# A change to a kernel

A Trainium2 kernel in raw Bass. Each change is traced through the code before it is run; then its result is given, and at the end why.

## The inputs

From the reference program:

~~~python
kernel_name = 'mk_xattn_ffn_d4_seqx_r8_0bc476'
~~~

The reference program's inputs, by name, type and shape:

~~~text
x: float32 [8, 128, 512]
ctx_4096: float32 [8, 128, 512]
mask_BxSxS2_bk0: bool [8, 128, 128]
mask_Bx1x4096_ff1: float32 [8, 1, 512]
mask_1x1xSxS2_ff0: float32 [1, 1, 128, 128]
L0_xattn_position_bias: float32 [32, 128, 128]
L0_xattn_ln_weight: float32 [512]
L0_xattn_w_q: float32 [4096, 512]
L0_xattn_w_k: float32 [4096, 512]
L0_xattn_w_v: float32 [4096, 512]
L0_xattn_w_out: float32 [512, 4096]
L0_ffn_w1: float32 [1376, 512]
L0_ffn_w3: float32 [1376, 512]
L0_ffn_w2: float32 [512, 1376]
L0_ffn_lora_A1: float32 [16, 512]
L0_ffn_lora_B1: float32 [1376, 16]
L0_ffn_lora_A3: float32 [16, 512]
L0_ffn_lora_B3: float32 [1376, 16]
L0_ffn_lora_A2: float32 [16, 1376]
L0_ffn_lora_B2: float32 [512, 16]
L1_xattn_Wq: float32 [64, 128]
L1_xattn_bq: float32 [64]
L1_xattn_Wk: float32 [64, 128]
L1_xattn_bk: float32 [64]
L1_xattn_Wv: float32 [64, 128]
L1_xattn_bv: float32 [64]
L1_xattn_Wo: float32 [128, 64]
L1_xattn_bo: float32 [128]
L1_ffn_c1_w: float32 [16, 512]
L1_ffn_c2_w: float32 [1792, 16]
L1_ffn_w1: float32 [1792, 512]
L1_ffn_w2t: float32 [1792, 512]
L2_xattn_Wq: float32 [4096, 512]
L2_xattn_Wk: float32 [1024, 512]
L2_xattn_Wv: float32 [1024, 512]
L2_xattn_Wo: float32 [512, 4096]
L2_xattn_q_norm_w: float32 [128]
L2_xattn_k_norm_w: float32 [128]
L2_ffn_W_base: float32 [512, 512]
L2_ffn_b_base: float32 [512]
L2_ffn_W_router: float32 [8, 512]
L2_ffn_A: float32 [8, 16, 512]
L2_ffn_B: float32 [8, 512, 16]
L3_xattn_Wq: float32 [512, 4096]
L3_xattn_bq: float32 [4096]
L3_xattn_Wkv: float32 [512, 2048]
L3_xattn_bkv: float32 [2048]
L3_xattn_Wo: float32 [4096, 512]
L3_xattn_bo: float32 [512]
L3_ffn_inter_w: float32 [512, 2048]
L3_ffn_inter_b: float32 [2048]
L3_ffn_output_w: float32 [2048, 512]
L3_ffn_output_b: float32 [512]
~~~

## The kernel

This version passes the check below. Parts that the changes do not touch are left out, as marked.

~~~python
from contextlib import ExitStack
import numpy as np
import concourse.bass as bass
from concourse import mybir
F32 = mybir.dt.float32
F32R = mybir.dt.float32r
I32 = mybir.dt.int32
U8 = mybir.dt.uint8
ALU = mybir.AluOpType
ACT = mybir.ActivationFunctionType
AX = mybir.AxisListType
P = 128
B = 8
S = 128
D = 512
DC = D // P
T = B * S
HALF = T // 2
BH = B // 2
# ... lines 20 to 30 left out
C_HEADS = 256
# ... lines 32 to 35 left out
C_COUNT = 363
# ... lines 37 to 39 left out
def wait(engine, semaphore, value):
    if isinstance(value, int) and value <= 0:
        return
    engine.wait_ge(semaphore, value)
# ... lines 44 to 46 left out
        self.before = before
        self.after = dict(before)
# ... lines 49 to 52 left out
    def wait(self, engine, name, n):
        if isinstance(n, int) and n <= 0:
            return
        engine.wait_ge(self.semaphores[name], n + self.before.get(name, 0))
class Attention:
    def __init__(self, layer, stage, semaphores, before):
# ... lines 59 to 62 left out
        self.normed = layer == 2
# ... lines 64 to 67 left out
        self.ring = 4 if self.own_kv else 5
# ... lines 69 to 83 left out
        for i in range(self.ring):
            totals["landed", i] = 16 * self.tiles // self.ring * NG
# ... lines 86 to 97 left out
    def block(self, n):
        return [t for t in self.order if not (isinstance(n, int) and n == NG - 1 and t[1])]
    def place(self, g, j, what):
# ... lines 101 to 103 left out
        at = self.block(g - ahead if isinstance(g, int) else None).index((what, ahead, j))
# ... lines 105 to 108 left out
    def slot(self, g, j, what):
        per, at = self.place(g, j, what)
        return at % self.ring
    def landing(self, g, j, what):
        per, at = self.place(g, j, what)
        return (per // self.ring) * g + (at // self.ring + 1)
# ... lines 115 to 123 left out
    def turn(self, g, j, what):
# ... lines 125 to 128 left out
        elif self.normed:
# ... lines 130 to 137 left out
class FeedForward:
    def __init__(self, name, stage, kind, chunks, semaphores, before, small=(), row=None):
        self.name, self.stage, self.kind, self.chunks, self.row = name, stage, kind, chunks, row
        self.low_rank = kind != "gelu"
        self.what = ["in", "in2", "out"] if kind == "silu" else ["in", "out"]
        self.ring = 2 * len(self.what)
# ... lines 144 to 147 left out
        totals = dict(split=nt, high_w=nt, pre_landed=16 * pre, pre_split=2 * pre, small_landed=16 * len(small),
                      sfull=silu + pick, tfull=pick, made=halves, high=halves, low=halves, outfull=outs, added=outs,
# ... lines 150 to 155 left out
        for i in range(self.ring):
            totals["landed", i] = 16 * len(range(i, nt, self.ring))
        self.small = small
        self.events = Events(semaphores, before, totals)
    NAMES = ("split high_w pre_landed pre_split small_landed sfull tfull made high low outfull added lowfull low2 "
             "low2_low low_low a_high a_split bmax equal weighed fmax picked").split() + [
                 (n, i) for n in ("pfull", "pfree") for i in range(2)] + [("landed", i) for i in range(6)]
    def tile(self, g, j, k):
        return len(self.what) * (GH * g + j) + k
    def out_batches(self, g, j):
        if isinstance(g, int) and g == 0 and j < 2:
            return []
        if self.kind == "pick":
            return list(range(BH)) if j % 2 == 0 else list(range(BH, B))
        return list(range(B)) if j % 2 == 0 else []
# ... lines 171 to 177 stand in the diff
        for i in range(2):
            found[n, i] = sem(f"L1_{n}{i}")
    return found
def mixture(sem):
    names = ("a_landed w_landed b_landed a_split w_split a_high w_high full copied route routed expd weighted "
             "turned high outfull added").split()
    return {n: sem(f"M2_{n}") for n in names}
def build(nc, ins, out):
    with ExitStack() as ctx:
        def sb(name, shape, dt=F32):
            return ctx.enter_context(nc.sbuf_tensor(name, shape, dt))
        def bank(name):
            return ctx.enter_context(nc.psum_tensor(name, [P, 512], F32))
        def sem(name):
            return ctx.enter_context(nc.semaphore(name))
        x = sb("x", [P, B, D])
        ctxT = sb("ctxT", [P, 2, DC, T], F32R)
        with nc.sbuf_tensor("spread1", [P, 8 * T], F32) as spread1:
            pass
        xnT = sb("xnT", [P, 2, DC, T], F32R)
        with nc.sbuf_tensor("stacks1", [P, 6 * T], F32R) as stacks1:
            pass
        acts = sb("acts", [P, 4, 2, T], F32R)
        w_in = sb("w_in", [P, 2, 2, D], F32R)
        w_kv = sb("w_kv", [P, 2, 2, D], F32R)
        w_out = sb("w_out", [P, 4, 2, D], F32R)
        sq = sb("sq", [P, T])
        ring = sb("ring", [P, 6, D])
# ... lines 206 to 213 left out
        brow = sb("brow", [P, D])
        consts = sb("consts", [P, C_COUNT])
# ... lines 216 to 219 left out
        moments = sb("moments", [P, B, 2])
        rstd = sb("rstd", [P, B])
# ... lines 222 to 233 left out
        with nc.sbuf_tensor("tail1", [P, T], F32) as tail1:
            pass
        low_in = sb("low_in", [P, T], F32R)
        with nc.sbuf_tensor("factors1", [P, 22 * P], F32) as factors1:
            pass
        low_b = sb("low_b", [P, 2, 11 * P], F32R)
        with nc.sbuf_tensor("w_kv2", [P, 2, 2, D], F32R) as w_kv2:
            pass
        with nc.sbuf_tensor("low_a2", [P, 11 * 96], F32R) as low_a2, nc.sbuf_tensor("low_b2", [96, D], F32R) as low_b2:
# ... lines 243 to 246 left out
        ident = consts[:, C_IDENT:C_IDENT + P]
        ones = consts[:, C_ONES:C_ONES + P]
        zeros512 = consts[:, C_ZERO:C_ZERO + 1].broadcast_to([P, 512])
# ... lines 250 to 256 left out
        mask_landed = sem("mask_landed")
# ... lines 258 to 260 left out
        mask_made = sem("mask_made")
        b_landed, b_high, b_split = sem("b_landed"), sem("b_high"), sem("b_split")
        kqn_made = sem("kqn_made")
        ln_stats, ln_moments, ln_shifted, ln_newton, ln_rstd, ln_normed, ln_full, ln_high, ln_low, ln_rms, ln_kept = (
            sem(f"ln_{n}") for n in "stats moments shifted newton rstd normed full high low rms kept".split())
# ... lines 266 to 279 left out
        F3 = FeedForward("F3", 7, "gelu", 16, ffn_sems, F1.events.after, row=2)
# ... lines 281 to 288 left out
        F0.before, F1.before, LA[2].before, F3.before = (last_uses(A) for A in (LA[0], F0, F1, LA[3]))
# ... lines 290 to 292 left out
        def pe_matmuls(pe, bank_ap, w_ap, rhs, chunks=DC, first=True, last=True):
            for c in range(chunks):
                for n, (a, b) in enumerate(PASSES):
                    mm = pe.matmul(bank_ap, w_ap(a, c), rhs(b, c), start=first and c == 0 and n == 0,
# ... lines 297 to 301 left out
        def pe_out(pe, b, slots, last=True):
            for n, s in enumerate(slots):
                mm = pe_matmuls(pe, outp[b % 2][:, :], lambda a, c: acts[:, s, a, b * S:(b + 1) * S],
# ... lines 305 to 307 left out
        def dve_rsqrt(dve, y, arg, tmp, shifted, newton, calls):
# ... lines 309 to 314 left out
            for n in range(3):
                dve.scalar_tensor_tensor(tmp, y, -0.5, y, ALU.mult, ALU.mult).then_inc(newton, 1)
                dve.wait_ge(newton, base + (3 * n + 1))
                dve.tensor_tensor(tmp, tmp, arg, ALU.mult).then_inc(newton, 1)
                dve.wait_ge(newton, base + (3 * n + 2))
                dve.scalar_tensor_tensor(y, tmp, 1.5, y, ALU.add, ALU.mult).then_inc(newton, 1)
                dve.wait_ge(newton, base + (3 * n + 3))
        probs = (tbuf, pbuf)
        normed = [tbuf[:, 0, :], tbuf[:, 1, :], pbuf[:, 0, :], pbuf[:, 1, :]]
# ... lines 324 to 329 left out
        def dve_ln_stats(dve, n, b):
# ... lines 331 to 334 left out
            dve.bn_aggr(moments[:, b, :], stats[:, b, :]).then_inc(ln_moments, 1)
        def dve_ln_rstd(dve, n, half):
            cols = slice(half * BH, half * BH + BH)
            dve.wait_ge(ln_moments, 8 * n + half * BH + BH)
            dve.tensor_scalar(nw_v[:, cols], moments[:, cols, 1], EPS, None, ALU.add).then_inc(ln_rstd, 1)
# ... lines 340 to 342 left out
            if n == 0:
                dve.scalar_tensor_tensor(rrms[:, cols], rstd[:, cols], 1.0, rstd[:, cols], ALU.mult,
                                         ALU.mult).then_inc(ln_rms, 1)
# ... lines 346 to 352 left out
        def dve_ln_norm(dve, n, b):
# ... lines 354 to 357 left out
            norm = dve.tensor_scalar(out_ap, x[:, b, :], moments[:, b, 0:1], rstd[:, b:b + 1], ALU.subtract, ALU.mult)
# ... lines 359 to 366 left out
        def pe_ln_turn(pe, n, b):
# ... lines 368 to 371 left out
            for c in range(DC):
                mm = pe.transpose(ln_banks[b % 4][:, c * P:(c + 1) * P], normed[b % 4][:, c * P:(c + 1) * P], ident)
# ... lines 374 to 410 left out
        def take_low_part(dve, A, half):
            A.events.wait(dve, ("pfree", half), 1)
            cols = slice(half * HALF, (half + 1) * HALF)
# ... lines 414 to 609 left out
        def attention_pe(pe, A):
# ... lines 611 to 615 left out
            def turn_values(g, j, half):
# ... lines 617 to 621 left out
                for b in range(BH):
                    mm = pe.transpose(turn[:, b * P:(b + 1) * P], vT[:, (half * BH + b) * S:(half * BH + b + 1) * S], ident)
                mm.then_inc(m["tfull"], 1)
            def turn_for_sums(g, j, what, taken):
                c = rms_call(g, j, what)
                src = kraw if what == "k" else qT
                for half in range(2):
# ... lines 629 to 632 left out
                    for b in range(BH):
                        t = slice((half * BH + b) * S, (half * BH + b + 1) * S)
                        mm = pe.transpose(proj[half][:, b * P:(b + 1) * P], src[:, t], ident)
                    mm.then_inc(m["qturned"], 1)
            def spread(g, j, g2, half):
# ... lines 638 to 640 left out
                for b in range(half * BH, (half + 1) * BH):
                    mm = pe.matmul(turn[:, (b % BH) * P:(b % BH + 1) * P], ones, diagonals[:, b * P:(b + 1) * P],
# ... lines 643 to 652 left out
            def scores(g, j):
                for half in range(2):
# ... lines 655 to 660 left out
                    for b in range(BH):
                        t = slice((half * BH + b) * S, (half * BH + b + 1) * S)
                        mm = pe.matmul(score[half][:, b * P:(b + 1) * P], qT[:, t], kT[:, t], start=True, stop=True)
                    mm.then_inc(m["sfull"], 1)
            def step(g, j):
# ... lines 666 to 677 left out
                for half in range(2):
# ... lines 679 to 681 left out
                    for b in range(BH):
                        mm = pe.transpose(turn[:, b * P:(b + 1) * P], probs[j % 2][:, half, b * P:(b + 1) * P], ident)
# ... lines 684 to 687 left out
                    for b in range(BH):
                        mm = pe.matmul(heado[:, b * P:(b + 1) * P], v[:, (half * BH + b) * S:(half * BH + b + 1) * S],
# ... lines 690 to 828 left out
        def attention_dve(dve, A):
# ... lines 830 to 861 left out
            def normalise(g, j, half):
                u = 2 * (GH * g + j) + half
                m.wait(dve, "exps", u + 1)
                dve.reciprocal(rinv[:, half, 0:BH], rowsum[:, half, 0:BH]).then_inc(m["rinv"], 1)
                m.wait(dve, "rinv", u + 1)
                if A.layer == 0:
                    dve.tensor_tensor(rinv[:, half, 0:BH], rinv[:, half, 0:BH], live[:, half * BH:(half + 1) * BH],
                                      ALU.mult).then_inc(m["rlive"], 1)
                    m.wait(dve, "rlive", u + 1)
                pb = probs[j % 2][:, half, :].rearrange("p (b k) -> p b k", b=BH)
                dve.tensor_tensor(pb, pb, rinv[:, half, 0:BH].unsqueeze(2).broadcast_to([P, BH, S]), ALU.mult)\
                   .then_inc(m["pready"], 1)
# ... lines 874 to 884 left out
            def norm_keys(g, j, g2, half):
                cols = slice(half * HALF, (half + 1) * HALF)
# ... lines 887 to 894 left out
            def step(g, j):
# ... lines 896 to 908 left out
                for half in range(2):
# ... lines 910 to 912 left out
                    cols = slice(half * HALF, (half + 1) * HALF)
# ... lines 914 to 992 left out
        def ffn_pool_first(pool, A):
# ... lines 994 to 1002 left out
            if A.kind == "silu":
                m.wait(pool, "small_landed", 32)
                a2 = low_a2[:, :].rearrange("p (c k r) -> p c k r", c=11, k=6)
                for k in range(6):
                    one = pool.tensor_tensor(a2[:, :, k, :], a2_raw.rearrange("p (c r) -> p c r", c=11),
# ... lines 1008 to 1011 left out
                for k in (1, 3, 5):
                    one = pool.tensor_tensor(a2[:, :, k, :], a2_raw.rearrange("p (c r) -> p c r", c=11),
# ... lines 1014 to 1033 left out
        def ffn_pe(pe, A):
# ... lines 1035 to 1037 left out
            def second_low(g, j):
                c = GH * g + j
                for half in range(2):
# ... lines 1041 to 1043 left out
                    for k in range(2):
                        mm = pe.matmul(ln_banks[half][0:96, :], low_a2[:, c * 96:(c + 1) * 96],
# ... lines 1046 to 1048 left out
            def out_product(p, slots, bs, last):
# ... lines 1050 to 1052 left out
                for b in bs:
                    m.wait(pe, "added", B * p + (b - 1))
                    more = last and A.kind == "silu"
                    mm = pe_out(pe, b, slots, last=not more)
                    if more:
# ... lines 1058 to 1060 left out
                        mm = pe.matmul(outp[b % 2][:, :], low_in[0:96, b * S:(b + 1) * S], low_b2[:, :], start=False, stop=True)
                    mm.then_inc(m["outfull"], 1)
            def chunks(g, js):
                for j in js:
                    c = GH * g + j
                    first = isinstance(c, int) and c == 0
                    if A.kind == "pick":
                        for half in range(2):
                            if half == 0:
                                m.wait(pe, "equal", 2 * c)
                            for b in range(BH):
                                t = half * BH + b
                                mm = pe.matmul(score[half][:, b * P:(b + 1) * P], low[0:16, t * S:(t + 1) * S],
# ... lines 1074 to 1076 left out
                    for half in range(2):
# ... lines 1078 to 1081 left out
                        mm = pe_matmuls(pe, proj[half][:, :], lambda a, k: w_in[:, j % 2, a, k * P:(k + 1) * P],
                                        lambda b, k: xnT[:, b, k, half * HALF:(half + 1) * HALF], last=A.kind != "silu")
                        if A.kind == "silu":
                            mm = pe.matmul(proj[half][:, :], low_b[:, 0, c * P:(c + 1) * P], low_in[:, half * HALF:(half + 1) * HALF],
# ... lines 1086 to 1100 left out
                    if A.kind == "pick":
                        for half in range(2):
                            m.wait(pe, "made", 2 * c + half - 1)
                            m.wait(pe, "picked", 2 * c + half + 1)
                            for b in range(BH):
                                mm = pe.transpose(ln_banks[half][:, b * P:(b + 1) * P], ptbuf[:, half, b * P:(b + 1) * P],
# ... lines 1107 to 1126 left out
        def ffn_act_high(act, A, g, j, what):
# ... lines 1128 to 1147 left out
            m.wait(act, ("landed", r), 16 * ((GH * len(A.what) // A.ring) * g + ((len(A.what) * j + k) // A.ring + 1)))
            act.activation(dst[:, 0, :], ring[:, r, :], ACT.Copy).then_inc(m["high_w"], 1)
# ... lines 1150 to 1153 left out
        def ffn_act(act, A):
            m = A.events
            pre = int(A.low_rank)
            def chunks(g, js):
                for j in js:
# ... lines 1159 to 1162 left out
                    for half in range(2):
                        m.wait(act, ("pfull", half), c + pre + 1)
                        if A.kind == "gelu":
# ... lines 1166 to 1168 left out
                            a.then_inc(m["made"], 1)
                            continue
                        m.wait(act, "made", 2 * c + half - 1)
# ... lines 1172 to 1175 left out
                    for half in range(2):
                        m.wait(act, "made", 2 * c + half + 1)
# ... lines 1178 to 1192 left out
        def ffn_dve(dve, A):
# ... lines 1194 to 1198 left out
            def low_part(c, j, half):
                m.wait(dve, "high", 2 * c + half + 1)
                cols = slice(half * HALF, (half + 1) * HALF)
# ... lines 1202 to 1221 left out
            def chunks(g, js):
                for j in js:
# ... lines 1224 to 1227 left out
                    if A.kind == "silu":
                        for half in range(2):
# ... lines 1230 to 1233 left out
                            dve.tensor_tensor(pbuf[:, half, :], score[half][:, :], tbuf[:, half, :], ALU.mult)\
                               .then_inc(m["made"], 1)
                    if A.kind == "pick":
# ... lines 1237 to 1239 left out
                        for half in range(2):
# ... lines 1241 to 1244 left out
                            dve.tensor_tensor(pbuf[:, half, :], ln_banks[half][:, :], tbuf[:, half, :], ALU.mult)\
                               .then_inc(m["made"], 1)
# ... lines 1247 to 1253 left out
            if A.row is not None:
                add_row(dve, A.row)
# ... lines 1256 to 1260 left out
            for half in range(2 if A.kind == "silu" else 0):
                m.wait(dve, "low2", half + 1)
                cols = slice(half * HALF, (half + 1) * HALF)
                dve.scalar_tensor_tensor(low_in[64:96, cols], ln_banks[half][64:96, :], 2.0,
                                         low_in[64:96, cols].bitcast(F32), ALU.mult, ALU.subtract)\
# ... lines 1266 to 1270 left out
        def row_sp(sp, n, name):
            wait(sp, row_added, B * n)
            if n == 0:
                sp.wait_ge(L1["v_made"], B)
# ... lines 1275 to 1281 left out
        PATCH = D // P
        H1, DH1 = 8, 8
        E1 = H1 * DH1
        UNITS = 2 * PATCH
        STACK, ROWS = 96, 98
        xn1 = [sq[:, i * D:(i + 1) * D] for i in range(2)]
        l1w = biasbuf[:, :, :].rearrange("p a n -> p (a n)")
        wv1, wo1 = l1w[:, 0:E1], l1w[0:E1 + 1, E1:E1 + P]
        wq3 = mask_bytes[:, 0:2 * STACK].bitcast(F32)
        bq3, bk3 = l1w[:, E1 + P:E1 + P + 2], vecs[:, V_BK1:V_BK1 + 2]
        v1 = spread1[:, :].rearrange("p (k n e) -> p k n e", k=2, n=PATCH)
        kstk = spare[:, :].bitcast(F32R).rearrange("p (k s n) -> p k s n", k=2, s=2)
        qstk = stacks1[:, 0:4 * D].rearrange("p (k s n) -> p k s n", k=2, s=2)
        kbd = stacks1[:, 4 * D:12 * D].rearrange("p (u n) -> p u n", u=UNITS)
        inv1 = tbuf[E1:P, 0, :]
        kraw1 = maskadd[:, :, :].rearrange("p b n -> p (b n)").rearrange("p (s n) -> p s n", s=2)
        live1 = brow[0:STACK, :]
        o1 = [flat[0:E1, b * D:(b + 1) * D] for b in range(B)]
        turn1, sum1 = [turn, outp[0]], [heado, outp[1]]
        tail_mask = [tbuf[0:E1, b, :] for b in range(2)] + [ring[0:E1, 4 + b, :] for b in range(2)] + \
                    [tail1[0:E1, b * D:(b + 1) * D] for b in range(2)] + \
                    [factors1[0:E1, 14 * P + b * D:14 * P + (b + 1) * D] for b in range(2)]
# ... lines 1304 to 1309 stand in the diff
            sp.dma_start(brow[:, 0:2 * E1], ins["L1_w"][:, 0:2 * E1]).then_inc(m["w_landed"], 16)
            sp.dma_start(l1w[:, 0:E1 + P], ins["L1_w"][:, 2 * E1:3 * E1 + P]).then_inc(m["w_landed"], 16)
            F0.events.wait(sp, "split", 3 * F0.chunks)
            def mask_row(b, rows):
                return ins["mask1"][b:b + 1].rearrange("a n -> (a n)").partition_broadcast(rows)
            def tail(b):
                sp.dma_start(tail_mask[b], mask_row(b, E1)).then_inc(m["tail_landed", b // 6], 16)
            for b in range(B):
                wait(sp, m["v_full"], b - 1)
                sp.dma_start(ring[:, b % 2, :], ins["ctx_tok"][b:b + 1].rearrange("a p n -> (a p) n"))\
                  .then_inc(m["ctx_landed", b % 2], 16)
                wait(sp, m["k_masked"], 2 * b - 2)
                sp.dma_start(ring[:, 2 + b % 2, :], mask_row(b, P)).then_inc(m["mask_landed", b % 2], 16)
                if b == 1:
                    F0.events.wait(sp, "outfull", B * ((F0.chunks + 1) // 2))
                    sp.dma_start(flat[E1:E1 + 1, :], ins["mask1"].rearrange("b n -> (b n)").partition_broadcast(1))\
                      .then_inc(m["mask_row_landed"], 16)
                    for c in range(B):
                        tail(c)
            sp.wait_ge(m["v_full"], B)
            sp.wait_ge(m["k_masked"], 2 * B)
        def l1_pool(pool):
            m = L1
            F0.events.wait(pool, "sfull", 2 * F0.chunks)
            for k in range(2):
                pool.memset(v1[:, k, :, :], 0.0).then_inc(m["padded"], 1)
                pool.wait_ge(m["padded"], 2 * k + 1)
                for block in diagonal_blocks(k, E1):
                    one = pool.memset(block, 1.0)
                one.then_inc(m["padded"], 1)
            F0.events.wait(pool, "outfull", B * ((F0.chunks + 1) // 2))
            pool.wait_ge(m["padded"], 4)
# ... lines 1342 to 1356 stand in the diff
                                       kstk[0:ROWS, b % 2, s, n * P:(n + 1) * P].bitcast(F32).unsqueeze(1)
                                       .broadcast_to([ROWS, 4, P]), heads, ALU.mult).then_inc(m["blocked"], 1)
        def l1_pool_tail(pool):
            m = L1
            pool.wait_ge(m["mask_row_landed"], 16)
            pool.wait_ge(m["tail_landed", 0], 96)
            pool.wait_ge(m["tail_landed", 1], 32)
            for b in range(B):
                pool.wait_ge(m["gelu"], b + 1)
                pool.tensor_tensor(o1[b], o1[b], tail_mask[b], ALU.mult).then_inc(m["weighed"], 1)
        def l1_pe(pe):
            m = L1
            pe.wait_ge(m["w_landed"], 32)
            pe.wait_ge(m["w_made"], 3)
            def project_k(b, s):
                pe.wait_ge(m["normed"], b + 1)
                if s == 0:
                    wait(pe, m["v_made"], b)
                else:
                    wait(pe, m["q_low"], 2 * b)
                pe.matmul(proj[s][0:STACK, :], wk3[:, s * STACK:(s + 1) * STACK], xn1[b % 2], start=True, stop=True)\
                  .then_inc(m["k_full"], 1)
            def project_q(b, s):
                pe.wait_ge(m["k_masked"], 2 * b + s + 1)
                pe.matmul(proj[s][0:STACK, :], wq3[:, s * STACK:(s + 1) * STACK], xn1[b % 2], start=True, stop=True)\
                  .then_inc(m["q_full"], 1)
            def project_v(b):
                pe.wait_ge(m["ctx_landed", b % 2], 16 * (b // 2 + 1))
                pe.wait_ge(m["q_low"], 2 * b + 1)
                for n in range(PATCH):
                    mm = pe.matmul(proj[0][:, n * E1:(n + 1) * E1], ring[:, b % 2, n * P:(n + 1) * P], wv1, start=True, stop=True)
                mm.then_inc(m["v_full"], 1)
            def scores(u):
                b, n, s = u // UNITS, u % UNITS // 2, u % 2
                pe.wait_ge(m["blocked"], u + 1)
                pe.wait_ge(m["q_low"], 2 * b + s + 1)
                wait(pe, m["exps"], u - 1)
                pe.matmul(score[s][:, :], qstk[0:ROWS, b % 2, s, n * P:(n + 1) * P], kbd[0:ROWS, u % UNITS, :],
                          start=True, stop=True).then_inc(m["sfull"], 1)
            def turn_probabilities(u):
                s = u % 2
                pe.wait_ge(m["exps"], u + 1)
                wait(pe, m["tfree", s], u // 2)
                for h in range(4):
                    mm = pe.transpose(turn1[s][:, h * P:(h + 1) * P], pbuf[:, s, h * P:(h + 1) * P], ident)
                mm.then_inc(m["tfull"], 1)
            def values(u):
# ... lines 1404 to 1414 stand in the diff
                if b + 1 >= B:
                    return
                if i < 2:
                    project_k(b + 1, i)
                elif i < 4:
                    project_q(b + 1, i - 2)
                elif i == 5:
                    project_v(b + 1)
# ... lines 1423 to 1427 left out
            pe.wait_ge(m["q_ones"], 1)
            pe.wait_ge(m["padded"], 4)
            for u in range(UNITS * B):
                scores(u)
                extras(u // UNITS, u % UNITS)
                if u >= 2:
                    turn_probabilities(u - 2)
                if u >= 3:
                    values(u - 3)
            u = UNITS * B
            turn_probabilities(u - 2)
            values(u - 3)
            turn_probabilities(u - 1)
            values(u - 2)
# ... lines 1442 to 1448 stand in the diff
                  .then_inc(m["out_full"], 1)
            pe_tail(pe, 3, out_product)
        def l1_act(act):
            m = L1
            act.wait_ge(m["w_landed"], 32)
            act.activation(bq3[0:STACK, :], vecs[0:STACK, V_BQ1:V_BQ1 + 2], ACT.Copy, scale=float(DH1) ** -0.5)\
               .then_inc(m["w_made"], 1)
            for dst, at, scale in ((wq3, 0, float(DH1) ** -0.5), (wk3[:, :], E1, 1.0)):
                act.activation(dst.rearrange("p (s r e) -> p s r e", s=2, r=3),
                               brow[:, at:at + E1].rearrange("p (s e) -> p s e", s=2).unsqueeze(2).broadcast_to([P, 2, 3, 32]),
                               ACT.Copy, scale=scale).then_inc(m["w_made"], 1)
            act.wait_ge(m["w_made"], 3)
            def high_of_keys(b, s):
                act.wait_ge(m["k_masked"], 2 * b + s + 1)
                wait(act, m["blocked"], UNITS * (b - 1))
                act.activation(kstk[0:STACK, b % 2, s, :], kraw1[0:STACK, s, :], ACT.Copy).then_inc(m["k_high"], 1)
            def high_of_queries(b, s):
                act.wait_ge(m["q_full"], 2 * b + s + 1)
                wait(act, m["sfull"], UNITS * (b - 1))
                act.activation(qstk[0:STACK, b % 2, s, :], proj[s][0:STACK, :], ACT.Identity, bias=bq3[0:STACK, s:s + 1])\
# ... lines 1469 to 1477 left out
            def take_turned(u):
                act.wait_ge(m["tfull"], u + 1)
                wait(act, m["av"], u - 1)
                act.activation(ptbuf[:, 0, :], turn1[0][:, :], ACT.Copy).then_inc(m["tfree", 0], 1)
            def extras(b, i):
# ... lines 1483 to 1486 left out
                elif i in (3, 4):
# ... lines 1488 to 1492 left out
                high_of_queries(0, s)
            for u in range(UNITS * B):
                exps(u)
                if u >= 2 and u % 2 == 0:
                    take_turned(u - 2)
                extras(u // UNITS, u % UNITS)
            take_turned(UNITS * B - 2)
            for b in range(B):
# ... lines 1501 to 1528 stand in the diff
            def low_of_queries(b, s):
                dve.wait_ge(m["q_high"], 2 * b + s + 1)
                dve.scalar_tensor_tensor(qstk[64:STACK, b % 2, s, :], proj[s][64:STACK, :], bq3[64:STACK, s:s + 1],
                                         qstk[64:STACK, b % 2, s, :].bitcast(F32), ALU.add, ALU.subtract).then_inc(m["q_low"], 1)
            def take_values(b):
                dve.wait_ge(m["v_full"], b + 1)
# ... lines 1535 to 1543 stand in the diff
                wait(dve, m["exps"], u - 1)
                dve.tensor_reduce(negmax[:, s, 0:4], score[s][:, :].rearrange("p (h j) -> p h j", h=4), AX.X, ALU.max,
                                  negate=True).then_inc(m["rowmax"], 1)
            def take_turned(u):
# ... lines 1548 to 1562 stand in the diff
                    elif i in (4, 5):
# ... lines 1564 to 1590 stand in the diff
                dve.wait_ge(m["added"], b + 1)
            dve_tail(dve, 3, add)
        EXPERTS, RANK = 8, 16
        ER = EXPERTS * RANK
        HL = ER + EXPERTS
        hl = spare[:, 0:B * HL].rearrange("p (b n) -> p b n", b=B)
        rt = [spare[:, B * HL + 64 * i:B * HL + 64 * (i + 1)].rearrange("p (b e) -> p b e", b=B) for i in range(6)]
        w_low = w_in[:, :, :, :].rearrange("p s a n -> p (s a n)")[:, 0:8 * HL].rearrange("p (c a n) -> p c a n", c=4, a=2)
        w_base = acts[:, 0:2, :, :].rearrange("p s a n -> p (s a n)").rearrange("p (c a n) -> p c a n", c=4, a=2)
        def m2_sp(sp):
            m = M2
            LA[2].events.wait(sp, "split", LA[2].tiles * NG)
            sp.dma_start(ring[:, 0:4, 0:HL], ins["M2_a"]).then_inc(m["a_landed"], 16)
            sp.dma_start(ring[:, 5, :], ins["M2_b"]).then_inc(m["b_landed"], 16)
            row_sp(sp, 0, "M2_bias")
            sp.wait_ge(m["a_split"], 1)
            sp.dma_start(ring[:, 0:4, :], ins["M2_w"]).then_inc(m["w_landed"], 16)
        def m2_pool(pool):
# ... lines 1609 to 1611 left out
            raw = ring[:, 0:4, 0:HL]
            zeros = consts[:, C_ZERO:C_ZERO + 1].unsqueeze(2)
            pool.tensor_tensor(w_low[:, :, 0, :], raw, zeros.broadcast_to([P, 4, HL]), ALU.add).then_inc(m["a_high"], 1)
            pool.wait_ge(m["a_high"], 1)
            pool.tensor_tensor(w_low[:, :, 1, :], raw, w_low[:, :, 0, :].bitcast(F32), ALU.subtract)\
                .then_inc(m["a_split"], 1)
            LA[2].events.wait(pool, "outfull", B * (NPAIR - 1))
            pool.wait_ge(m["w_landed"], 16)
            pool.tensor_tensor(w_base[:, :, 0, :], ring[:, 0:4, :], zeros.broadcast_to([P, 4, D]), ALU.add)\
                .then_inc(m["w_high"], 1)
            pool.wait_ge(m["w_high"], 1)
            pool.tensor_tensor(w_base[:, :, 1, :], ring[:, 0:4, :], w_base[:, :, 0, :].bitcast(F32), ALU.subtract)\
                .then_inc(m["w_split"], 1)
        def m2_pe(pe):
            m = M2
            pe.wait_ge(m["a_split"], 1)
            for b in range(B):
                pe.wait_ge(ln_low, 8 * ln_no(5) + b + 1)
                wait(pe, m["copied"], b - 1)
                mm = pe_matmuls(pe, proj[b % 2][:, 0:HL], lambda a, c: xnT[:, a, c, b * S:(b + 1) * S],
                                lambda a, c: w_low[:, c, a, :])
                mm.then_inc(m["full"], 1)
# ... lines 1634 to 1641 left out
            def product(b):
# ... lines 1643 to 1647 left out
                pe.matmul(outp[b % 2][:, :], ptbuf[:, b % 2, 0:P], ring[:, 5, :], start=False, stop=True)\
# ... lines 1649 to 1664 left out
        def m2_dve(dve):
# ... lines 1666 to 1671 left out
            wide = [t.rearrange("p (b e f) -> p b e f", b=B, e=EXPERTS) for t in (tbuf[:, 0, :], tbuf[:, 1, :])]
            mine = logits.unsqueeze(3).broadcast_to([P, B, EXPERTS, EXPERTS])
            other = logits.unsqueeze(2).broadcast_to([P, B, EXPERTS, EXPERTS])
            dve.tensor_tensor(wide[0], other, mine, ALU.is_gt).then_inc(m["route"], 1)
            dve.tensor_tensor(wide[1], other, mine, ALU.is_equal).then_inc(m["route"], 1)
            dve.wait_ge(m["route"], 2)
            less = consts[:, C_LESS:C_LESS + 64].unsqueeze(1).broadcast_to([P, B, 64])
            dve.tensor_tensor(tbuf[:, 1, :].rearrange("p (b n) -> p b n", b=B), tbuf[:, 1, :].rearrange("p (b n) -> p b n", b=B),
                              less, ALU.mult).then_inc(m["route"], 1)
# ... lines 1681 to 1686 left out
            dve.tensor_reduce(rt[0], wide[0], AX.X, ALU.add).then_inc(m["route"], 1)
            dve.wait_ge(m["route"], 7)
            dve.wait_ge(m["expd"], 1)
            dve.scalar_tensor_tensor(rt[2], rt[0], 1.5, rt[1], ALU.is_lt, ALU.mult).then_inc(m["routed"], 1)
# ... lines 1691 to 1693 left out
            dve.reciprocal(rinv[:, 0, :], rowmax[:, 1, :]).then_inc(m["routed"], 1)
            dve.wait_ge(m["routed"], 3)
            dve.scalar_tensor_tensor(rt[3], rt[2], 2.0, rinv[:, 0, :].unsqueeze(2).broadcast_to([P, B, EXPERTS]),
                                     ALU.mult, ALU.mult).then_inc(m["routed"], 1)
# ... lines 1698 to 1707 left out
        def start_sp(sp):
            sp.dma_start(consts[:, :], ins["consts"]).then_inc(consts_landed, 16)
            sp.dma_start(vecs[:, :], ins["vecs"]).then_inc(consts_landed, 16)
            for n in range(8):
                if n % 4 == 0:
                    sp.dma_start(x[:, n:n + 4, :], ins["x"][:, n:n + 4, :]).then_inc(x_landed[n // 4], 16)
                if n == 4:
                    sp.dma_start(mask_bytes[:, :], ins["mask0"]).then_inc(mask_landed, 16)
# ... lines 1716 to 1720 left out
        def start_act(act):
            for n in range(8):
                cols = slice((n % 2) * HALF, (n % 2 + 1) * HALF)
                act.wait_ge(ctx_landed[n % 4], 16 * (n // 4 + 1))
                act.activation(ctxT[:, 0, n // 2, cols], ring[:, n % 4, :], ACT.Copy).then_inc(ctx_high, 1)
        def start_pool(pool):
            pool.wait_ge(consts_landed, 32)
            for n in range(8):
                cols = slice((n % 2) * HALF, (n % 2 + 1) * HALF)
                pool.wait_ge(ctx_high, n + 1)
                pool.tensor_tensor(ctxT[:, 1, n // 2, cols], ring[:, n % 4, :],
                                   ctxT[:, 0, n // 2, cols].bitcast(F32), ALU.subtract).then_inc(ctx_split, 1)
        def start_dve(dve):
            dve.wait_ge(consts_landed, 32)
            dve.scalar_tensor_tensor(kqn[:, :], vecs[:, V_QN:V_QN + 1], LA[2].scale, vecs[:, V_KN:V_KN + 1], ALU.mult,
                                     ALU.mult).then_inc(kqn_made, 1)
            dve_tail(dve, 0, None)
            dve.wait_ge(mask_landed, 16)
            dve.tensor_scalar(maskadd[:, :, :].rearrange("p b n -> p (b n)"), mask_bytes[:, :].bitcast(U8), -1.0, MASKED, ALU.add, ALU.mult).then_inc(mask_made, 1)
            dve.wait_ge(mask_made, 1)
            dve.tensor_reduce(live[:, :], maskadd[:, :, :], AX.X, ALU.max).then_inc(mask_made, 1)
            dve.wait_ge(mask_made, 2)
            dve.tensor_scalar(live[:, :], live[:, :], -1.0, None, ALU.is_gt).then_inc(mask_made, 1)
            dve.wait_ge(mask_made, 3)
# ... lines 1745 to 1749 left out
        block = ctx.enter_context(nc.Block())
        @block.sync
        def _(sp):
            start_sp(sp)
            sp.dma_start(sq[:, :], ins["F0_b"][:, 0:T]).then_inc(b_landed, 16)
            sp.dma_start(ring[:, 4, 0:11 * P - T], ins["F0_b"][:, T:11 * P]).then_inc(b_landed, 16)
# ... lines 1756 to 1911 left out
~~~

## The check

Each version is built for the chip and then run in the instruction-level simulator with its race detector on. The run must end, and the outputs must be finite and agree with the reference within bounds. A version can fail by a data race, a semaphore race, a deadlock, NaN or inf, wrong values, a read of memory that it has not written, or a refusal by the build. The simulator fills memory that was never written with NaN and refuses most reads of bytes that still belong to an earlier tile.

## Change 1, to the kernel above

~~~diff
--- before.py
+++ after.py
@@ -171,7 +171,7 @@
     def out_tile(self, pair, slots):
         return len(self.what) * (2 * pair + len(slots))
 def small_attention(sem):
-    names = ("w_landed w_made mask_row_landed padded q_ones normed mask_made k_full k_masked k_high k_low blocked q_full "
+    names = ("w_landed w_made mask_row_landed padded q_ones normed live_made rows_made k_full k_masked k_high k_low blocked q_full "
              "q_high q_low v_full v_made sfull rowmax exps tfull av inverted onorm gelu weighed out_full added").split()
     found = {n: sem(f"L1_{n}") for n in names}
     for n in ("ctx_landed", "mask_landed", "tail_landed", "tfree"):
@@ -1304,6 +1304,11 @@
         def diagonal_blocks(k, first):
             wide = spread1[:, k * 4 * H1 * P:(k + 1) * 4 * H1 * P].rearrange("p (n e) -> p n e", n=PATCH)
             return [wide[:, :, h * (P + DH1) + first:h * (P + DH1) + first + DH1] for h in range(H1)]
+        def all_blocks(k):
+            wide = spread1[:, k * 4 * H1 * P:(k + 1) * 4 * H1 * P].rearrange("p (n e) -> p n e", n=PATCH)
+            every = P + DH1
+            padded = wide[:, :, 0:(H1 - 1) * every].rearrange("p n (h e) -> p n h e", h=H1 - 1)
+            return padded[:, :, :, 0:DH1], wide[:, :, (H1 - 1) * every:(H1 - 1) * every + DH1]
         def l1_sp(sp):
             m = L1
             F0.events.wait(sp, "pre_split", 2)
@@ -1342,15 +1347,34 @@
             pool.memset(qstk[STACK:ROWS, :, :, :].bitcast(F32), 1.0).then_inc(m["q_ones"], 1)
             heads = consts[0:ROWS, C_HEADS:C_HEADS + 4].unsqueeze(2).broadcast_to([ROWS, 4, P])
             pool.wait_ge(m["q_ones"], 1)
+            def mask_keys(b):
+                pool.wait_ge(m["mask_landed", b % 2], 16 * (b // 2 + 1))
+                row = ring[:, 2 + b % 2, :]
+                wait(pool, m["k_masked"], 2 * b)
+                pool.tensor_scalar(live1, row[0:STACK, :], 0.0, None, ALU.is_gt).then_inc(m["live_made"], 1)
+                pool.wait_ge(m["live_made"], b + 1)
+                wait(pool, m["blocked"], UNITS * (b - 1))
+                pool.tensor_scalar(kstk[STACK:ROWS, b % 2, :, :], row[STACK:ROWS, :].unsqueeze(1).broadcast_to([2, 2, D]), 0.0,
+                                   consts[STACK:ROWS, C_HEADS + 4:C_HEADS + 5], ALU.is_le, ALU.mult).then_inc(m["rows_made"], 1)
+                pool.wait_ge(m["rows_made"], b + 1)
+            def norm(b):
+                wait(pool, m["q_full"], 2 * b - 2)
+                pool.tensor_scalar(xn1[b % 2], x[:, b, :], moments[:, b, 0:1], rstd[:, b:b + 1], ALU.subtract, ALU.mult)\
+                    .then_inc(m["normed"], 1)
+            pool.wait_ge(m["w_made"], 3)
+            mask_keys(0)
             for b in range(B):
                 wait(pool, m["blocked"], UNITS * b)
                 for s in range(2):
                     pool.wait_ge(m["k_high"], 2 * b + s + 1)
                     pool.tensor_tensor(kstk[32:64, b % 2, s, :], kraw1[32:64, s, :], kstk[32:64, b % 2, s, :].bitcast(F32),
                                        ALU.subtract).then_inc(m["k_low"], 1)
-                pool.wait_ge(m["mask_made"], 2 * b + 2)
                 pool.wait_ge(m["k_low"], 2 * b + 2)
+                if b + 1 < B:
+                    mask_keys(b + 1)
                 for u in range(UNITS):
+                    if u == UNITS // 2 and b + 2 < B:
+                        norm(b + 2)
                     n, s = divmod(u, 2)
                     wait(pool, m["sfull"], UNITS * (b - 1) + u + 1)
                     pool.tensor_tensor(kbd[0:ROWS, u, :].rearrange("p (h j) -> p h j", h=4),
@@ -1404,11 +1428,12 @@
                 b, n, s = u // UNITS, u % UNITS // 2, u % 2
                 if u % UNITS == 0:
                     pe.wait_ge(m["v_made"], b + 1)
-                    wait(pe, m["onorm"], b - 1)
+                if u % 4 == 0:
+                    wait(pe, m["onorm"], 2 * b - 1 + n // 2)
                 pe.wait_ge(m["tfree", s], u // 2 + 1)
                 for h in range(4):
                     e = (4 * s + h) * P
-                    mm = pe.matmul(sum1[b % 2][:, n * P:(n + 1) * P], v1[:, b % 2, n, e:e + P],
+                    mm = pe.matmul(sum1[n // 2][:, n % 2 * P:(n % 2 + 1) * P], v1[:, b % 2, n, e:e + P],
                                    ptbuf[:, s, h * P:(h + 1) * P], start=s == 0 and h == 0, stop=s == 1 and h == 3)
                 mm.then_inc(m["av"], 1)
             def extras(b, i):
@@ -1442,7 +1467,7 @@
             values(u - 1)
             def out_product(b):
                 if b == 1:
-                    pe.wait_ge(m["onorm"], B)
+                    pe.wait_ge(m["onorm"], 2 * B)
                 pe.wait_ge(m["weighed"], b + 1)
                 wait(pe, m["added"], b - 1)
                 pe.matmul(outp[b % 2][:, :], wo1, flat[0:E1 + 1, b * D:(b + 1) * D], start=True, stop=True)\
@@ -1501,28 +1526,18 @@
                 if b == B - 1:
                     ffn_act_first(act, F1)
                     ffn_act_high(act, F1, 0, 0, "out")
-                act.wait_ge(m["onorm"], b + 1)
+                act.wait_ge(m["onorm"], 2 * b + 2)
                 act.activation(o1[b], o1[b], ACT.Gelu, bias=vecs[0:E1, V_BV1:V_BV1 + 1]).then_inc(m["gelu"], 1)
             act_tail(act, 3)
         def l1_dve(dve):
             m = L1
             dve.wait_ge(ln_newton, 9 * LN_CALLS_AT_L1)
             def norm(b):
-                wait(dve, m["q_full"], 2 * b - 2)
                 dve.tensor_scalar(xn1[b % 2], x[:, b, :], moments[:, b, 0:1], rstd[:, b:b + 1], ALU.subtract, ALU.mult)\
                    .then_inc(m["normed"], 1)
-            def mask_keys(b):
-                dve.wait_ge(m["mask_landed", b % 2], 16 * (b // 2 + 1))
-                dve.wait_ge(m["w_made"], 3)
-                wait(dve, m["k_masked"], 2 * b)
-                row = ring[:, 2 + b % 2, :]
-                dve.tensor_scalar(live1, row[0:STACK, :], 0.0, None, ALU.is_gt).then_inc(m["mask_made"], 1)
-                wait(dve, m["blocked"], UNITS * (b - 1))
-                dve.tensor_scalar(kstk[STACK:ROWS, b % 2, :, :], row[STACK:ROWS, :].unsqueeze(1).broadcast_to([2, 2, D]), 0.0,
-                                  consts[STACK:ROWS, C_HEADS + 4:C_HEADS + 5], ALU.is_le, ALU.mult).then_inc(m["mask_made"], 1)
             def take_keys(b, s):
                 dve.wait_ge(m["k_full"], 2 * b + s + 1)
-                dve.wait_ge(m["mask_made"], 2 * b + 1)
+                dve.wait_ge(m["live_made"], b + 1)
                 wait(dve, m["k_low"], 2 * (b - 1) + s + 1)
                 dve.scalar_tensor_tensor(kraw1[0:STACK, s, :], proj[s][0:STACK, :], bk3[0:STACK, s:s + 1], live1, ALU.add,
                                          ALU.mult).then_inc(m["k_masked"], 1)
@@ -1535,9 +1550,9 @@
                 dve.wait_ge(m["padded"], 2 * min(b + 1, 2))
                 wait(dve, m["av"], UNITS * (b - 1))
                 made = proj[0][:, 0:PATCH * E1].rearrange("p (n h d) -> p n h d", n=PATCH, h=H1)
-                for h, block in enumerate(diagonal_blocks(b % 2, 0)):
-                    one = dve.tensor_copy(block, made[:, :, h, :])
-                one.then_inc(m["v_made"], 1)
+                most, rest = all_blocks(b % 2)
+                dve.tensor_copy(most, made[:, :, 0:H1 - 1, :])
+                dve.tensor_copy(rest, made[:, :, H1 - 1, :]).then_inc(m["v_made"], 1)
             def maxima(u):
                 s = u % 2
                 dve.wait_ge(m["sfull"], u + 1)
@@ -1548,15 +1563,16 @@
                 dve.wait_ge(m["tfull"], u + 1)
                 wait(dve, m["av"], u - 1)
                 dve.tensor_copy(ptbuf[:, 1, :], turn1[1][:, :]).then_inc(m["tfree", 1], 1)
-            def normalise(b):
-                dve.wait_ge(m["av"], UNITS * (b + 1))
-                wait(dve, m["onorm"], b)
-                dve.reciprocal(inv1, sum1[b % 2][E1:2 * E1, :]).then_inc(m["inverted"], 1)
-                dve.wait_ge(m["inverted"], b + 1)
-                dve.tensor_tensor(o1[b], sum1[b % 2][0:E1, :], inv1, ALU.mult).then_inc(m["onorm"], 1)
+            def invert(b, n):
+                dve.wait_ge(m["av"], UNITS * b + 4 * (n // 2 + 1))
+                wait(dve, m["onorm"], 2 * b - 1 + n // 2)
+                dve.reciprocal(inv1[:, n * P:(n + 1) * P], sum1[n // 2][E1:2 * E1, n % 2 * P:(n % 2 + 1) * P])\
+                   .then_inc(m["inverted"], 1)
+            def normalise(b, half):
+                dve.wait_ge(m["inverted"], PATCH * b + 2 * half + 2)
+                cols = slice(2 * half * P, 2 * (half + 1) * P)
+                dve.tensor_tensor(o1[b][:, cols], sum1[half][0:E1, 0:2 * P], inv1[:, cols], ALU.mult).then_inc(m["onorm"], 1)
             def extras(b, i):
-                if i == 3 and b:
-                    normalise(b - 1)
                 if b + 1 < B:
                     if i < 2:
                         take_keys(b + 1, i)
@@ -1564,27 +1580,35 @@
                         low_of_queries(b + 1, i - 4)
                     elif i == 6:
                         take_values(b + 1)
-                if b + 2 < B:
-                    if i == 6:
-                        norm(b + 2)
-                    elif i == 7:
-                        mask_keys(b + 2)
+                if i == 7:
+                    invert(b, 0)
+                if b:
+                    if i == 0:
+                        invert(b - 1, 1)
+                    elif i == 2:
+                        normalise(b - 1, 0)
+                    elif i in (3, 4):
+                        invert(b - 1, i - 1)
+                    elif i == 6:
+                        normalise(b - 1, 1)
             norm(0)
-            mask_keys(0)
+            norm(1)
             for s in range(2):
                 take_keys(0, s)
-            norm(1)
             for s in range(2):
                 low_of_queries(0, s)
             take_values(0)
-            mask_keys(1)
             for u in range(UNITS * B):
                 maxima(u)
                 if u >= 2 and u % 2:
                     take_turned(u - 2)
                 extras(u // UNITS, u % UNITS)
             take_turned(UNITS * B - 1)
-            normalise(B - 1)
+            invert(B - 1, 1)
+            normalise(B - 1, 0)
+            for n in range(2, PATCH):
+                invert(B - 1, n)
+            normalise(B - 1, 1)
             def add(b):
                 dve.wait_ge(m["out_full"], b + 1)
                 dve.tensor_tensor(x[:, b, :], x[:, b, :], outp[b % 2][:, :], ALU.add).then_inc(m["added"], 1)
~~~

### Trace

1. The hunks, in order.
- Names: `mask_made` is replaced by `live_made` and `rows_made`.
- `all_blocks(k)`: two views of `spread1`.
- Pool: gains `mask_keys` (reads `ring[:, 2 + b % 2]`, writes `live1` = `brow` and `kstk[96:98]`) and `norm(b + 2)` (writes `xn1`, increments `normed`).
- PE `values`: `sum1[n // 2]`, columns `n % 2 * P`; a wait on `onorm` every four units.
- `out_product` waits for `2 * B`; ACT gelu waits for `2 * b + 2`.
- DVE: loses `mask_keys` and the later norms; `take_keys` waits on `live_made`; `take_values` uses two copies; `normalise` is split into `invert`/`normalise(b, half)`.

2. `all_blocks`. `wide` is [P, 4, 1024]; one step is 128 + 8 = 136. Seven blocks cover 0:952, taking 0:8 of each; the last is 952:960. The old `diagonal_blocks(k, 0)` gave h*136 to h*136+8, so the bytes are the same. Shapes [P,4,7,8] and [P,4,8] match `made`. The increment sits on the second copy only, which rests on VectorE's strict FIFO, as the Trainium skill describes that queue.

3. PSUM banks. With PATCH = 4 and UNITS = 8, units 8b..8b+3 write `heado` columns 0:256 and 8b+4..8b+7 write `outp[1]`. Each n group runs from its own start to its own stop before the next begins, so a later start clears bits of finished groups only and leaves the data. At u = 8b, PE waits for `onorm` 2b-1, which is `normalise(b-1, 0)`; at u = 8b+4 it waits for 2b, which is `normalise(b-1, 1)`. `invert(b, 0)` and `(b, 1)` wait for `av` 8b+4, after the last write to `heado`; `(b, 2)` and `(b, 3)` wait for 8b+8. DVE therefore never reads a bank in which PE is writing. At b = 0 `outp[1]` is used earlier than before; its old readers are F0's adds, which precede the LN that DVE awaits through `ln_newton`, before `normed` reaches PE. Closed.

4. `inv1` and counts. The order of `inverted` is (b,0) at i = 7, then (b,1), (b,2), (b,3) at i = 0, 3, 4 of b+1, giving 4b+1..4b+4. `normalise(b, 0)` at i = 2 needs 4b+2, and `normalise(b, 1)` at i = 6 needs 4b+4. Overwriting `inv1` waits for `onorm` 2b-1 (half 0) or 2b (half 1), the last reader of that half. At the end: `invert(7,1)`, 30; normalise; two more inverts, 32; `onorm` 16 = `2 * B`. Closed.

5. Could DVE and PE block each other? `values(8b)` is in PE trip 8b+3 and needs `normalise(b-1, 0)` from DVE trip 8b+2, whose `maxima` needs `scores(8b+2)` only. `values(8b+4)` in trip 8b+7 needs DVE trip 8b+6. `invert(b, 0)` in DVE trip 8b+7 needs `values(8b+3)` from PE trip 8b+6. No cycle. The last trip, `values(60)`, needs `onorm` 14, set at i = 6 of b = 7.

6. `normed` now has two incrementing engines. DVE gives 1 and 2; Pool's `norm(2)` waits for `q_full` 2. Before that Pool has waited for `k_high` 2, which follows `k_masked`, which DVE posts after `norm(1)` in its FIFO. So value 2 is always DVE's and value 3 Pool's. `xn1[b % 2]` is overwritten after `q_full` 2b+2, its last reader. Moments and rstd reach Pool by the same chain. Legal: SBUF operands only, and both pointer scalars are fp32.

7. Pool `mask_keys`, forward dependencies. `w_made` 3 protects `brow`; `k_masked` 2b protects `live1`; `blocked` 8(b-1) protects the `kstk` slot. `rows_made` is awaited before the `kbd` products read `kstk[0:98]`. `take_keys(b)` waits for `live_made` b+1. Pool `mask_keys(b+1)` needs `k_masked` 2b+2, already given by `k_high`. No cycle.

8. The reuse of the mask slots of `ring`. The removed DVE `mask_keys` came before `take_keys` on the same queue, so `k_masked` covered both reads of `row`. SP still has:
`wait(sp, m["k_masked"], 2 * b - 2)` and then `sp.dma_start(ring[:, 2 + b % 2, :], mask_row(b, P))`.
The second read, `row[STACK:ROWS, :]`, is now on Pool, after the `live_made` increment and with its own semaphore `rows_made`. `take_keys` asks for `live_made` only. Does anything else put that read before the DMA?

9. Slot reuse for general b, with c = b-2 ≥ 1. SP also waited for `v_full` b-1, that is `project_v(c)`. PE issues it in `extras(c-1, 5)`, after `scores(8(c-1)+5)`, which waits for `blocked` 8(c-1)+6. Pool increments `blocked` for c-1 only after `mask_keys(c)` has passed `pool.wait_ge(m["rows_made"], ...)`. So for b = 3..7 the DMA is ordered after the row read.

10. Now b = 2, c = 0. SP waits for `v_full` 1 and `k_masked` 2, then writes all 128 partitions of `ring[:, 2, :]`. `project_v(0)` belongs to the prologue, ahead of every `scores`. Its visible waits are `ctx_landed` and `q_low` 1. `q_low` 1 follows `q_high`, `q_full`, `k_masked`, then `live_made` 1 and `k_full`. None contains `rows_made`, or a Pool instruction after it. `take_keys(0, s)` has a `k_low` wait of s-1 ≤ 0, hence none; `high_of_keys(0)` and `high_of_queries(0)` have non-positive `blocked` and `sfull` waits. PE's `q_ones` and `padded` waits concern Pool work issued before `mask_keys(0)`. The prologue lines of PE and part of ACT's are left out, but they call functions whose waits are printed, and only Pool's printed lines wait on `rows_made`.

11. Could SP's b == 1 branch order it? It waits for F0's `outfull` and starts DMAs into `flat` and the tail masks; it waits for nothing from this Pool read. Thus Pool's read of `ring[96:98, 2, :]` in `mask_keys(0)` and the b = 2 mask DMA's write to those bytes have no edge between them. In time the Pool instruction is short and the chain to the DMA is long, so values would probably survive, but the order is only likely, not enforced.

12. Weighing. The banks, the `inv1` halves, the `normed` hand-over and the progress of all queues close. One fault remains: the mask slot's first reuse, where `k_masked` no longer vouches for the second read. A detector that works from ordering should report it at the b = 2 mask DMA; one that sees only accesses overlapping in time could let it by. The forecast is a data race.

Verdict before the run: it fails with a data race (chance of passing: 24 in 100).

### Result

The version failed with a data race.

~~~text
RaceCondition: Single-core race (core 0)
WRITE(ring) without proper synchronization with prior op READ(ring) which is Pool instruction #337, but this WRITE is only synchronized with Pool instructions through #336. The current op is SDMA packets on HWDGE queue of SP (qSPDynamicHW) engines 0,1,2,3,4,5,6,7,8,9,10,11,12,13,14,15 (#227 on engine 0).
Prior Instruction I-1363 :  PL TensorScalarPtr wait:S[L1_live_made]>=1 out=[dt.float32r@spare_set+196608:[[2048, 2], [1, 1024]]] in=[dt.float32@ring_set+295936:[[3072, 2], [0, 2], [1, 512]], 0, dt.float32@consts_set+35108:[[363, 2], [1, 1]]] op0=AluOpType.is_le reverse0=False op1=AluOpType.mult reverse1=False apply_transpose=False is_tensor_scalar_addr=False is_scalar_tensor_tensor=False is_tensor_tensor_scan=False negate_second_output=False  update:S[L1_rows_made]++1
Current Instruction I-384 :  SP DMACopy wait:S[L1_k_masked]>=2 out=[dt.float32@ring_set+1024:[[3072, 128], [1, 512]]] in=[dt.float32@in_mask1_set+1024:[[0, 128], [1, 512]]] queue=qSPDynamicHW mode=Copy oob_is_err=True cce_op=AluOpType.bypass single_packet=False ant_dge_precooked=True  update:S[L1_mask_landed0]+=16
~~~

## Trying a fix

Step 10 found this: Pool #337, I-1363, is the `ring[96:98, 2, :]` read that raises `L1_rows_made`; I-384 is the b = 2 mask DMA, waiting for `L1_k_masked` 2 and ordered only through Pool #336. SP needs `rows_made` b - 1 before reusing that slot.

~~~diff
--- before.py
+++ after.py
@@ -1325,4 +1325,5 @@
                   .then_inc(m["ctx_landed", b % 2], 16)
                 wait(sp, m["k_masked"], 2 * b - 2)
+                wait(sp, m["rows_made"], b - 1)
                 sp.dma_start(ring[:, 2 + b % 2, :], mask_row(b, P)).then_inc(m["mask_landed", b % 2], 16)
                 if b == 1:
~~~

At b = 2 the new wait asks for `rows_made` 1, the count that `mask_keys(0)` posts; generally b - 1 covers `mask_keys(b - 2)`, whose own mask DMA was issued earlier, so no cycle forms. After the loop, `v_full` 8 already follows `mask_keys(7)` through `blocked`. Pool waits for each `rows_made` count before the next increment. The remaining risk is a later fault, in left-out lines or the new PSUM schedule, that the early stop hid. Chance of passing: 86 in 100.

The patched version passed the check.

The pass confirms the wait on `rows_made`; the patched version was not run on a chip. It cures the fault: SP waits for the read itself before refilling the slot. No part of the change and no safe overlap is given up. The kept `k_masked` wait is now more than this slot needs, since `live_made` precedes `rows_made` and `take_keys` does not read the row. No printed line shows another place to mend.

## Why change 1 failed

The rule comes from the code and the message: a semaphore covers only what precedes its increment. Before the change both reads of `row` stood on DVE ahead of `take_keys`, so `k_masked` came after them in one queue. On a chip the DMA could overwrite the row before Pool reads it, giving wrong mask rows; no run on a chip is shown, and no timing is printed that says how likely it is.

The trace in hindsight. Steps 8 to 10 decided it. Recounted: `blocked` 8(c-1)+6 does cover b = 3 to 7; `onorm` 14 and 16 and `inverted` 30 and 32 hold. Step 5 says too much with "only": `maxima(u)` also has the printed `wait(dve, m["exps"], u - 1)`, which at u = 8b+2 asks for `exps` of units up to 8b and does not wait on `values(8b)`, so its finding of no cycle stands. Step 10 rested partly on left-out prologue lines of PE and ACT, and step 3 on unprinted F0 adds before LN. The result settles step 12's doubt: the checker judges by ordering, not by overlap in time. The pass of the patched version, with one wait added, supports the findings of steps 2 to 7 in the simulator.

To carry over. When a read of a slot that is filled again moves to another engine or to another semaphore, check that the wait before the refill still follows that read, at the slot's first reuse too, where prologue work may satisfy the other guards too early.
